# A change to a kernel

A Trainium2 kernel in raw Bass. Each change is traced through the code before it is run; then its result is given, and at the end why.

## The inputs

From the reference program:

~~~python
kernel_name = 'mk_xattn_ffn_d1_seqx_r8_9e6e47'
~~~

The reference program's inputs, by name, type and shape:

~~~text
x: float32 [16, 128, 256]
fside_S2_0: float32 [128]
ctx_2048: float32 [16, 128, 256]
L0_xattn_k: float32 [16, 256]
L0_ffn_Wg: float32 [16, 256]
L0_ffn_W1: float32 [16, 176, 256]
L0_ffn_W3: float32 [16, 176, 256]
L0_ffn_W2: float32 [16, 256, 176]
L0_ffn_Ws1: float32 [352, 256]
L0_ffn_Ws3: float32 [352, 256]
L0_ffn_Ws2: float32 [256, 352]
~~~

## The kernel

This version passes the check below. Parts that the changes do not touch are left out, as marked.

~~~python
from contextlib import ExitStack
import numpy as np
import concourse.bass as bass
from concourse import mybir
ALU = mybir.AluOpType
ACT = mybir.ActivationFunctionType
AX_X = mybir.AxisListType.X
F32 = mybir.dt.float32
BF16 = mybir.dt.bfloat16
I32 = mybir.dt.int32
U32 = mybir.dt.uint32
P = 128
B, D, L = 16, 128, 256
H, C = 16, 8
HH = H // 2
UNITS = B * D // P
LB = L // P
KV = HH * P
EPS = 1e-5
E, TOPK, G = 16, 4, 4
# ... lines 21 to 24 left out
NSH = 2
TOK = B * D
REGION = TOK + P
TILES = TOK * TOPK // P + E
ROW = L + 2 * E
SW = NSH * INTER
CHUNKS = tuple((c, min(P, SW - c)) for c in range(0, SW, P))
GT = 4
GROUPS = UNITS // GT
BATCHES = 2
TB = UNITS // BATCHES
ROUTE0 = TB + 2
# ... lines 37 to 49 stand in the diff
        def sem(name):
            return ctx.enter_context(nc.semaphore(name))
        bank = [ctx.enter_context(nc.psum_tensor(f"bank{i}", [P, 512], F32)) for i in range(8)]
        w13 = sb("w13", [P, E, LB, 2 * INTER])
        ws13 = sb("ws13", [P, LB, 2, SW])
        ws2 = sb("ws2", [P, len(CHUNKS), L])
        w2 = sb("w2", [HI, E, 2, L])
        wg = sb("wg", [P, LB, E])
        toep = sb("toep", [P, H, L])
        ctx_rep = sb("ctx_rep", [P, 2, HH, L])
        kv = sb("kv", [P, 2, LB, KV])
        prod = sb("prod", [P, 4, 2, L])
# ... lines 62 to 68 left out
        resid = sb("resid", [P, UNITS, L])
        rows = sb("rows", [P, UNITS, ROW])
        xn_tr_all = sb("xn_tr_all", [P, UNITS, LB, P])
        logits = sb("logits", [P, UNITS, E])
        st1 = sb("st1", [P, 2, 16])
        st2 = sb("st2", [P, 2, 16])
        ident = sb("ident", [P, P])
        sum_i = sb("sum_i", [P, 2, 32])
        blocks = sb("blocks", [P, P])
        skip_w = sb("skip_w", [P, 2, P])
        bias_c = sb("bias_c", [P, 2])
        neg_half = sb("neg_half", [P, 1])
        before = sb("before", [P, P], BF16)
        ones = sb("ones", [P, P], BF16)
        low = sb("low", [P, G, G])
        io_e = sb("io_e", [P, E])
        io_tok = sb("io_tok", [P, UNITS])
# ... lines 86 to 91 stand in the diff
        sel_bf = sb("sel_bf", [P, UNITS, E], BF16)
        slot_i = sb("slot_i", [P, UNITS, TOPK], I32)
# ... lines 94 to 99 stand in the diff
        late = w13[:, E - LATE:E, :, :].rearrange("p e b n -> p (e b n)")
        tmp = [late, ctx_rep[:].rearrange("p q h l -> p (q h l)")]
        wide_m = kv_flat[0:1, 2048:2048 + TILES * E].rearrange("p (t e) -> p t e", e=E)
        meta = kv_flat[0:1, 2048 + TILES * E:2048 + TILES * (E + 6)].rearrange("p (i t) -> p i t", i=6)
        tf = toep[:].rearrange("p h l -> p (h l)")
        cut = [0]
        def carve(n):
            cut[0] += n
            return tf[:, cut[0] - n:cut[0]]
        xg = [carve(ROW) for _ in range(DEPTH)]
        x_tr = [carve(L).rearrange("p (b n) -> p b n", b=LB) for _ in range(2)]
        act1 = [carve(INTER) for _ in range(2)]
        hid = [carve(INTER) for _ in range(2)]
        hid_tr = [carve(2 * P)[0:HI, :].rearrange("p (b n) -> p b n", b=2) for _ in range(2)]
        y_sb = [carve(L) for _ in range(DEPTH)]
        gate_c = [carve(2) for _ in range(DEPTH)]
        act_s = [kv_flat[:, 3 * GT * P:4 * GT * P], prod[:, 0, :, :].rearrange("p h l -> p (h l)")]
# ... lines 117 to 127 stand in the diff
        tr_ps = bank[6][:, 0:L].rearrange("p (b n) -> p b n", b=LB)
        xn_ps = bank[7][:, 0:L].rearrange("p (b n) -> p b n", b=LB)
        logit_ps = bank[7][:, 0:E]
        rank_ps = [bank[i][:, at:at + TB * E].rearrange("p (t e) -> p t e", e=E) for i, at in ((5, 256), (6, 0))]
        count_ps = bank[6][:, 256:256 + UNITS * E].rearrange("p (t e) -> p t e", e=E)
        up_ps = [bank[i][:, 0:2 * INTER] for i in (0, 1)]
        ht_ps = [bank[i][0:HI, 0:2 * P].rearrange("p (b n) -> p b n", b=2) for i in (2, 3)]
        dn_ps = [bank[i][:, 0:L] for i in (4, 5)]
        xt_ps = [bank[i][:, 0:L].rearrange("p (b n) -> p b n", b=LB) for i in (6, 7)]
        wait_taken = sem("wait_taken")
        k_in, k_zero, toep_in = sem("k_in"), sem("k_zero"), [sem(f"toep_in{n}") for n in range(4)]
        bias_in, wg_in, wsh_in, w_in = sem("bias_in"), sem("wg_in"), sem("wsh_in"), sem("w_in")
        x0_in, x_in = sem("x0_in"), [sem("x_in0"), sem("x_in1")]
        ctr_in, cn_in, cr_in = ([sem(f"{n}{q}") for q in range(2)] for n in ("ctx_tr_in", "ctx_n_in", "ctx_rep_in"))
        const = sem("const")
        skipw_ready, sums_ready = sem("skipw_ready"), sem("sums_ready")
        s1a, s1b, s1c, s1d = sem("bn1"), sem("mean1"), sem("vareps1"), sem("rstd1")
        v_ready, vc_ready, vt_ps, vt_ready = sem("v_ready"), sem("vc_ready"), sem("vt_ps"), sem("vt_ready")
        kv0_ready, kv1_ready = sem("kv0_ready"), sem("kv1_ready")
        conv_done, prod_ready, even_done, sum_done = sem("conv_done"), sem("prod_ready"), sem("even_done"), sem("sum_done")
        g_done, skip_ready, xa_ready, resid_ready = sem("g_done"), sem("skip_ready"), sem("xa_ready"), sem("resid_ready")
        s2a, s2b, s2c, s2d, s2e = sem("bn2"), sem("mean2"), sem("vareps2"), sem("rstd2"), sem("shift2")
        xn_ready, row_ready, xt_done, xnt_ready, xnt_all = (
            sem("xn_ready"), sem("row_ready"), sem("xt_done"), sem("xnt_ready"), sem("xnt_all"))
        logits_done, logits_ready = sem("logits_done"), sem("logits_ready")
        r = sem("route_step")
        counted, pad_ready = sem("counted"), sem("pad_ready")
        mx_sub, exp_done, sel_ready, rank_done, slots_ready, map_ready = (
            sem("mx_sub"), sem("exp_done"), sem("sel_ready"), sem("rank_done"), sem("slots_ready"), sem("map_ready"))
        scattered, padded = sem("scattered"), sem("padded")
        s_up, s_silu, s_hid, s_down = sem("shared_up"), sem("shared_silu"), sem("shared_hid"), sem("shared_down")
        rows_in = [sem(f"rows_in{b}") for b in range(DEPTH)]
        xtr_ps, xtr_ready, up_done, silu_done, hid_ready, ht_done, htr_ready, dn_done = (
            sem("xtr_ps"), sem("xtr_ready"), sem("up_done"), sem("silu_done"), sem("hid_ready"), sem("ht_done"),
# ... lines 162 to 171 stand in the diff
            return bass.AP(part.tensor, part.offset + P - 1, [list(part.ap[0]), [P, LB], [-1, P]])
        def at_least(eng, s, n):
            if isinstance(n, int) and n <= 0:
                return
            eng.wait_ge(s, n)
        def part(eng):
            eng.sem_inc(wait_taken, 1)
        def units(eng, step, between):
            for u in range(4):
                step(u, u % 2, u // 2 + 1 + u % 2, u == 0, False)
            with eng.Fori(2, ROUTE0 // 2) as it:
                step(it * 2, 0, it + 1, False, False)
                step(it * 2 + 1, 1, it + 2, False, False)
            for u in range(ROUTE0, UNITS):
                between(u)
                step(u, u % 2, u // 2 + 1 + u % 2, False, u == UNITS - 1)
            between(UNITS)
        def routed(eng, step):
            for t in range(2 * DEPTH):
                step(t, t % DEPTH, t // DEPTH)
            with eng.Fori(2, TILES // DEPTH - 1) as it:
                for b in range(DEPTH):
                    step(it * DEPTH + b, b, it)
            for b in range(DEPTH):
# ... lines 196 to 202 stand in the diff
                late = not (isinstance(u, int) and u < 2)
                if late:
                    sp.dma_start(resid[:, bass.ds(u, 1), :].rearrange("p a l -> p (a l)"),
                                 x_d[bass.ds(u, 1)].rearrange("a p l -> (a p) l")).then_inc(x_in[q], 16)
                    sp.wait_ge(kv0_ready, u - 1)
                    sp.wait_ge(kv1_ready, u - 1)
                if what in ("tr", None):
                    sp.dma_start(ctx_tr[:, q, :, :].rearrange("p b n -> p (b n)"),
                                 ctxt_d[bass.ds(u, 1)].rearrange("a p n -> (a p) n")).then_inc(ctr_in[q], 16)
                if late:
                    sp.wait_ge(skip_ready, u - 1)
                    sp.wait_ge(vc_ready, u - 1)
                if what in ("n", None):
                    sp.dma_start(ctx_n[:, q, :],
                                 ctx_d[bass.ds(u, 1)].rearrange("a p l -> (a p) l")).then_inc(cn_in[q], 16)
                if late:
                    sp.wait_ge(prod_ready, (u - 1) * 4)
                src = ctxr_d[bass.ds(u, 1)].rearrange("a g n -> (a g) n")
                src = src.unsqueeze(1).to_broadcast([2 * C, C, HH * L])
                if what in ("rep", None):
                    sp.dma_start(ctx_rep[:, q, :, :].rearrange("p h l -> p (h l)"), src).then_inc(cr_in[q], 16)
            def load_expert(e, landed):
                sp.dma_start(w13[:, bass.ds(e, 1), :, :].rearrange("p a b n -> p (a b n)"),
                             w13_d[:, bass.ds(e, 1), :, :].rearrange("p a b n -> p (a b n)")).then_inc(landed, 16)
                sp.dma_start(w2[:, bass.ds(e, 1), :, :].rearrange("p a b n -> p (a b n)"),
                             w2_d[:, bass.ds(e, 1), :, :].rearrange("p a b n -> p (a b n)")).then_inc(landed, 16)
            sp.dma_start(resid[:, 0:2, :], x_d[0:2].rearrange("u p l -> p u l")).then_inc(x0_in, 16)
# ... lines 230 to 235 left out
            def load_toep(q):
                for part in range(2):
                    h = q * HH + part * HH // 2
                    first = kpad_d[h:h + HH // 2, 0:L]
                    window = bass.AP(first.tensor, first.offset, [[1, P], [3 * P, HH // 2], [1, L]])
# ... lines 241 to 249 left out
            with sp.Fori(1, (E - LATE) // 2) as it:
                load(it * 2, 0)
                load_expert(it * 2, w_in)
                load(it * 2 + 1, 1)
                load_expert(it * 2 + 1, w_in)
# ... lines 255 to 257 left out
                    sp.dma_start(ws13[:], ws13_d).then_inc(wsh_in, 16)
                elif u == E - LATE + 1:
                    sp.dma_start(ws2[:, 0:2, :], ws2_d[0:2 * P].rearrange("(c p) l -> p c l", p=P)).then_inc(wsh_in, 16)
                    sp.dma_start(ws2[0:SW - 2 * P, 2, :], ws2_d[2 * P:]).then_inc(wsh_in, 16)
                else:
                    load_expert(u - (E - LATE + 2), w_in)
            sp.wait_ge(slots_ready, 1)
            with sp.Fori(E - LATE, E) as e:
                load_expert(e, w_in)
            sp.wait_ge(pad_ready, 1)
            with sp.Fori(0, E) as e:
# ... lines 269 to 274 stand in the diff
            def gather(t, b, before):
                if tail_tile(t):
                    at = sp.value_load(tile_row[0:1, t:t + 1], min_val=0, max_val=E * REGION)
                    sp.dma_start(rows[:, b, :], rows_d[bass.ds(at, P)]).then_inc(tail_in[b], 16)
                    return
                if not (isinstance(t, int) and t < DEPTH):
                    sp.wait_ge(xtr_ps, t - (DEPTH - 1))
# ... lines 282 to 311 stand in the diff
            def copy_v(u, q):
                act.wait_ge(vt_ps, u + 1)
                if not (isinstance(u, int) and u < 2):
                    act.wait_ge(kv0_ready, u - 1)
                    act.wait_ge(kv1_ready, u - 1)
                nc.scalar.activation(v_tr[:, q, :, :], tr_ps, ACT.Copy).then_inc(vt_ready, 1)
            def normal(u, q):
                act.wait_ge(s2e, u + 1)
                if not (isinstance(u, int) and u < 2):
                    act.wait_ge(xt_done, u - 1)
                part(act)
                nc.scalar.activation(xn[:, q, :], resid[:, bass.ds(u, 1), :].rearrange("p a l -> p (a l)"),
                                     ACT.Identity, bias=st2[:, q, 10:11], scale=st2[:, q, 9:10]).then_inc(xn_ready, 1)
                nc.scalar.activation(rows[:, bass.ds(u, 1), 0:L].rearrange("p a l -> p (a l)"),
                                     resid[:, bass.ds(u, 1), :].rearrange("p a l -> p (a l)"),
                                     ACT.Identity, bias=st2[:, q, 10:11], scale=st2[:, q, 9:10]).then_inc(row_ready, 1)
            def copy_xn(u, q):
                act.wait_ge(xt_done, u + 1)
                if not (isinstance(u, int) and u < 2):
                    act.wait_ge(logits_done, u - 1)
                nc.scalar.activation(xn_tr[:, q, :, :], xn_ps, ACT.Copy).then_inc(xnt_ready, 1)
                nc.scalar.activation(xn_tr_all[:, bass.ds(u, 1), :, :].rearrange("p a b n -> p (a b) n"), xn_ps,
                                     ACT.Copy).then_inc(xnt_all, 1)
            def copy_logits(u):
                act.wait_ge(logits_done, u + 1)
                part(act)
                nc.scalar.activation(logits[:, bass.ds(u, 1), :].rearrange("p a e -> p (a e)"), logit_ps,
                                     ACT.Copy).then_inc(logits_ready, 1)
            def step(u, q, landed, first, last):
                second = not (isinstance(u, int) and u < 2)
# ... lines 342 to 350 left out
            def exponentials(b):
                act.wait_ge(mx_sub, b + 1)
                nc.scalar.activation(tmp[b][:, TB * E:2 * TB * E], tmp[b][:, 0:TB * E], ACT.Exp).then_inc(exp_done, 1)
# ... lines 354 to 357 left out
            def src_tr(w, p):
                if not (isinstance(w, int) and w < 2):
# ... lines 360 to 362 left out
            def silu(w, p):
                act.wait_ge(up_done, w + 1)
                if not (isinstance(w, int) and w < 2):
                    act.wait_ge(hid_ready, w - 1)
                nc.scalar.activation(act1[p], up_ps[p][:, 0:INTER], ACT.Silu).then_inc(silu_done, 1)
            def store_y(t, p, b, before):
                act.wait_ge(dn_done, t + 1)
                at_least(act, y_sent[b], before * 16)
                nc.scalar.activation(y_sb[b], dn_ps[p], ACT.Copy).then_inc(y_ready, 1)
# ... lines 372 to 392 left out
            def routed_step(t, b, before):
                p = b % 2
                silu(t, p)
                if not (isinstance(t, int) and t == TILES - 1):
                    src_tr(t + 1, 1 - p)
                if not (isinstance(t, int) and t < 2):
                    store_y(t - 2, p, (b - 2) % DEPTH, before if b >= 2 else before - 1)
            routed(act, routed_step)
            store_y(TILES - 2, 0, DEPTH - 2, TILES // DEPTH - 1)
            store_y(TILES - 1, 1, DEPTH - 1, TILES // DEPTH - 1)
        @block.gpsimd
        def _(pool):
            n = [0]
            def done(ins):
                n[0] += 1
                ins.then_inc(const, 1)
                pool.wait_ge(const, n[0])
            nc.gpsimd.memset(zeros, 0.0).then_inc(k_zero, 1)
            done(nc.gpsimd.memset(neg_half[:], -0.5))
            done(nc.gpsimd.memset(ident[:], 0.0))
            done(nc.gpsimd.affine_select(out=ident[:], in_=ident[:], compare_op=ALU.not_equal, fill=1.0, base=0,
                                         pattern=[[-1, P]], channel_multiplier=1))
            done(nc.gpsimd.memset(sum_i[:], 0.0))
            done(nc.gpsimd.memset(blocks[:], 1.0))
            bv = blocks[:].rearrange("p (n j) -> p n j", j=C)
            done(nc.gpsimd.affine_select(out=bv, in_=bv, compare_op=ALU.is_ge, fill=0.0, base=0,
                                         pattern=[[-C, P // C], [0, C]], channel_multiplier=1))
            done(nc.gpsimd.affine_select(out=bv, in_=bv, compare_op=ALU.is_ge, fill=0.0, base=C - 1,
                                         pattern=[[C, P // C], [0, C]], channel_multiplier=-1))
# ... lines 422 to 424 left out
            def v_ctx(u, q, landed):
                pool.wait_ge(v_ready, u + 1)
                if not (isinstance(u, int) and u < 2):
                    pool.wait_ge(resid_ready, u - 1)
                pool.wait_ge(cn_in[q], landed * 16)
                nc.gpsimd.tensor_tensor(vc[:, q, :].rearrange("p (b n) -> p b n", b=LB), v_forward(q),
                                        ctx_n[:, q, :].rearrange("p (b n) -> p b n", b=LB), ALU.mult).then_inc(vc_ready, 1)
            def kv_block1(u, q, landed):
                pool.wait_ge(vt_ready, u + 1)
                if not (isinstance(u, int) and u < 2):
                    pool.wait_ge(conv_done, 4 * (u - 1))
                pool.wait_ge(ctr_in[q], landed * 16)
                nc.gpsimd.tensor_tensor(
                    kv[:, q, 1, :].rearrange("p (g i j) -> p g i j", i=C, j=C),
                    v_tr[:, q, 1, :].rearrange("p (g i) -> p g i", i=C).unsqueeze(3).to_broadcast([P, 2 * HH, C, C]),
                    ctx_tr[:, q, 1, :].rearrange("p (g j) -> p g j", j=C).unsqueeze(2).to_broadcast([P, 2 * HH, C, C]),
                    ALU.mult).then_inc(kv1_ready, 1)
            def x_work(u, q):
                pool.wait_ge(xa_ready, u + 1)
                pool.wait_ge(skip_ready, u + 1)
                rv = resid[:, bass.ds(u, 1), :].rearrange("p a l -> p (a l)")
                nc.gpsimd.tensor_tensor(rv, rv, skip[:, q, :], ALU.add).then_inc(resid_ready, 1)
# ... lines 447 to 460 left out
            def scatter(u):
                pool.wait_ge(slots_ready, u // TB + 1)
                pool.wait_ge(row_ready, u + 1)
                for k in range(TOPK):
                    pool.indirect_dma_start(
                        rows_d, bass.IndirectOffsetOnAxis(ap=slot_i[:, u, k:k + 1].bitcast(U32), axis=0),
                        rows[:, u, :], None).then_inc(scattered, 16)
            def routing_constants():
                done(nc.gpsimd.memset(ones[:], 1.0))
                done(nc.gpsimd.affine_select(out=before[:], in_=ones[:], compare_op=ALU.is_gt, fill=0.0, base=0,
                                             pattern=[[1, P]], channel_multiplier=-1))
                done(nc.gpsimd.memset(low[:], 1.0))
                done(nc.gpsimd.affine_select(out=low[:], in_=low[:], compare_op=ALU.is_gt, fill=0.0, base=0,
                                             pattern=[[1, G], [-1, G]], channel_multiplier=0))
                exact = dict(allow_small_or_imprecise_dtypes=True)
                done(nc.gpsimd.iota(io_e[:], [[1, E]], base=0, channel_multiplier=0, **exact))
                done(nc.gpsimd.iota(io_tok[:], [[P, UNITS]], base=0, channel_multiplier=1, **exact))
# ... lines 478 to 485 stand in the diff
                    routing_constants()
                if u >= SCATTER0:
                    scatter(u - SCATTER0)
            v_stats(0, 0)
            kv_block1(0, 0, 1)
            v_ctx(0, 0, 1)
            units(pool, step, between)
            x_work(UNITS - 1, 1)
# ... lines 494 to 516 stand in the diff
                return resid[:, bass.ds(u, 1), :].rearrange("p a l -> p (a l)")
            def stats1(u, q, landed):
                if isinstance(u, int) and u < 2:
                    dve.wait_ge(x0_in, 16)
                else:
                    dve.wait_ge(x_in[q], (landed - 1) * 16)
                    part(dve)
                nc.vector.bn_stats(st1[:, q, 0:6], tile(u)).then_inc(s1a, 1)
                dve.wait_ge(s1a, u + 1)
                part(dve)
                nc.vector.bn_aggr(st1[:, q, 6:8], st1[:, q, 0:6]).then_inc(s1b, 1)
                dve.wait_ge(s1b, u + 1)
                nc.vector.tensor_scalar(st1[:, q, 8:9], st1[:, q, 7:8], EPS, None, ALU.add).then_inc(s1c, 1)
            def norm1(u, q):
                dve.wait_ge(s1d, u + 1)
                if not (isinstance(u, int) and u < 2):
                    dve.wait_ge(vt_ps, u - 1)
                    dve.wait_ge(vc_ready, u - 1)
                nc.vector.tensor_scalar(v_forward(q), tile(u).rearrange("p (b n) -> p b n", b=LB), st1[:, q, 6:7], st1[:, q, 9:10],
                                        ALU.subtract, ALU.mult).then_inc(v_ready, 1)
            def kv_block0(u, q, landed):
                dve.wait_ge(ctr_in[q], landed * 16)
                dve.wait_ge(vt_ready, u + 1)
                if not (isinstance(u, int) and u < 2):
                    dve.wait_ge(conv_done, 4 * (u - 1))
                nc.vector.tensor_tensor(
                    kv[:, q, 0, :].rearrange("p (g i j) -> p g i j", i=C, j=C),
                    v_tr[:, q, 0, :].rearrange("p (g i) -> p g i", i=C).unsqueeze(3).to_broadcast([P, 2 * HH, C, C]),
                    ctx_tr[:, q, 0, :].rearrange("p (g j) -> p g j", j=C).unsqueeze(2).to_broadcast([P, 2 * HH, C, C]),
                    ALU.mult).then_inc(kv0_ready, 1)
            def product(u, q, g, landed, first):
# ... lines 548 to 553 left out
                nc.vector.tensor_tensor(prod[:, g, :, :], y_ps[g], ctx_rep[:, q, h0:h0 + 3:2, :],
                                        ALU.mult).then_inc(prod_ready, 1)
            def add_x(u, q):
                dve.wait_ge(sum_done, u + 1)
                nc.vector.tensor_tensor(tile(u), o_ps, tile(u), ALU.add).then_inc(xa_ready, 1)
            def skip_term(u, q):
                dve.wait_ge(g_done, u + 1)
                if not (isinstance(u, int) and u < 2):
                    dve.wait_ge(resid_ready, u - 1)
                nc.vector.tensor_tensor(skip[:, q, :], g_ps, ctx_n[:, q, :], ALU.mult).then_inc(skip_ready, 1)
            def stats2(u, q):
# ... lines 565 to 568 left out
                if not (isinstance(u, int) and u < 2):
# ... lines 570 to 573 left out
                nc.vector.tensor_scalar(st2[:, q, 8:9], st2[:, q, 7:8], EPS, None, ALU.add).then_inc(s2c, 1)
            def shift2(u, q):
                dve.wait_ge(s2d, u + 1)
                nc.vector.scalar_tensor_tensor(st2[:, q, 10:11], st2[:, q, 6:7], -1.0, st2[:, q, 9:10],
                                               ALU.mult, ALU.mult).then_inc(s2e, 1)
            def step(u, q, landed, first, last):
# ... lines 580 to 583 left out
                if isinstance(u, int) and u >= ROUTE0:
# ... lines 585 to 588 left out
                if first:
                    dve.wait_ge(bias_in, 16)
                    dve.wait_ge(const, C_BLOCKS)
                    for i in range(2):
                        nc.vector.tensor_scalar(skip_w[:, i, :], blocks[:], bias_c[:, i:i + 1], None, ALU.mult
                                                ).then_inc(skipw_ready, 1)
                if isinstance(u, int) and u == ROUTE0 + 3:
# ... lines 596 to 603 left out
                if isinstance(u, int) and u >= ROUTE0:
# ... lines 605 to 610 left out
            dve.wait_ge(const, C_SUM)
            for par in range(2):
                nc.vector.tensor_reduce(sum_i[:, par, 16 * par:16 * par + 16].rearrange("p (b j) -> p b j", j=C),
                                        ident[:].rearrange("p (b i j) -> p b j i", b=2, i=C), AX_X, ALU.add
# ... lines 615 to 617 left out
            def then(ins):
                n[0] += 1
                ins.then_inc(r, 1)
                dve.wait_ge(r, n[0])
            NE = TB * E
            def flat(b, i):
                return tmp[b][:, i * NE:(i + 1) * NE]
            def te(b, i):
                return flat(b, i).rearrange("p (t e) -> p t e", e=E)
# ... lines 627 to 630 left out
            def onehot(b):
                return tmp[b][:, 12 * NE:16 * NE].rearrange("p (t k e) -> p t k e", t=TB, k=TOPK)
            def wide(b):
                return tmp[b][:, 16 * NE:20 * NE]
            def tiles_of(b):
                return slice(b * TB, (b + 1) * TB)
            def less_max(b):
                lg = logits[:, tiles_of(b), :]
                mx = small(b, 0, TB)
                dve.wait_ge(logits_ready, (b + 1) * TB)
                then(nc.vector.tensor_reduce(mx, lg, AX_X, ALU.max))
                nc.vector.tensor_tensor(te(b, 0), lg, mx.unsqueeze(2).to_broadcast([P, TB, E]),
                                        ALU.subtract).then_inc(mx_sub, 1)
            def scores(b):
                total, part_of = small(b, TB, TB), small(b, 2 * TB, TB)
                dve.wait_ge(exp_done, b + 1)
                then(nc.vector.tensor_reduce(total, te(b, 1), AX_X, ALU.add))
                then(nc.vector.reciprocal(part_of, total))
                then(nc.vector.tensor_tensor(te(b, 3), te(b, 1), part_of.unsqueeze(2).to_broadcast([P, TB, E]),
                                             ALU.mult))
            def groups(b):
                best = small(b, 32, TB * G)
                then(nc.vector.tensor_reduce(best, flat(b, 3).rearrange("p (n i) -> p n i", i=GE), AX_X, ALU.max))
                gm = best.rearrange("p (t g) -> p t g", g=G)
                other = gm.unsqueeze(2).to_broadcast([P, TB, G, G])
                own = gm.unsqueeze(3).to_broadcast([P, TB, G, G])
                then(nc.vector.tensor_tensor(tgg(b, 4), other, own, ALU.is_equal))
                then(nc.vector.tensor_tensor(tgg(b, 5), other, own, ALU.is_gt))
                dve.wait_ge(const, C_ALL)
                then(nc.vector.tensor_tensor(tgg(b, 4), tgg(b, 4), low[:].unsqueeze(1).to_broadcast([P, TB, G, G]),
                                             ALU.mult))
                then(nc.vector.tensor_tensor(tgg(b, 5), tgg(b, 4), tgg(b, 5), ALU.add))
            def keep_groups(b):
                rank, top = small(b, 64, TB * G), small(b, 96, TB * G)
                then(nc.vector.tensor_reduce(rank, flat(b, 5).rearrange("p (n o) -> p n o", o=G), AX_X, ALU.add))
                then(nc.vector.tensor_scalar(top, rank, TOP_G - 0.5, None, ALU.is_lt))
                kept = top.unsqueeze(2).to_broadcast([P, TB * G, GE])
                ng = lambda i: flat(b, i).rearrange("p (n i) -> p n i", i=GE)
                then(nc.vector.tensor_tensor(ng(4), ng(3), kept, ALU.mult))
                then(nc.vector.scalar_tensor_tensor(ng(5), kept, -1.0, ng(4), ALU.add, ALU.add))
            def choose(b):
                for t in range(TB):
                    last = nc.vector.max(top8[:, b * TB + t, :], te(b, 5)[:, t, :])
                then(last)
                for t in range(TB):
                    last = nc.vector.max_index(top_i[:, b * TB + t, :], top8[:, b * TB + t, :], te(b, 5)[:, t, :])
                then(last)
            def choices(b):
                idx_f = small(b, 128, TB * TOPK).rearrange("p (t k) -> p t k", k=TOPK)
                then(nc.vector.tensor_copy(idx_f, top_i[:, tiles_of(b), 0:TOPK]))
                then(nc.vector.tensor_tensor(onehot(b), idx_f.unsqueeze(3).to_broadcast([P, TB, TOPK, E]),
                                             io_e[:].unsqueeze(1).unsqueeze(1).to_broadcast([P, TB, TOPK, E]),
                                             ALU.is_equal))
            def marks(b):
                then(nc.vector.tensor_tensor(te(b, 4), onehot(b)[:, :, 0, :], onehot(b)[:, :, 1, :], ALU.add))
                then(nc.vector.tensor_tensor(te(b, 6), onehot(b)[:, :, 2, :], onehot(b)[:, :, 3, :], ALU.add))
                then(nc.vector.tensor_tensor(te(b, 7), te(b, 4), te(b, 6), ALU.add))
                nc.vector.tensor_copy(sel_bf[:, tiles_of(b), :], te(b, 7)).then_inc(sel_ready, 1)
# ... lines 689 to 700 stand in the diff
                                             io_reg[:].unsqueeze(1).to_broadcast([P, TB, E]), ALU.add))
            def slots(b):
                wv = wide(b).rearrange("p (t k e) -> p t k e", k=TOPK, e=E)
                then(nc.vector.tensor_tensor(wv, onehot(b), te(b, 2).unsqueeze(2).to_broadcast([P, TB, TOPK, E]),
                                             ALU.mult))
                slot_f = small(b, 160, TB * TOPK)
                then(nc.vector.tensor_reduce(slot_f, wide(b).rearrange("p (n e) -> p n e", e=E), AX_X, ALU.add))
                nc.vector.tensor_copy(slot_i[:, tiles_of(b), :].rearrange("p t k -> p (t k)"), slot_f
                                      ).then_inc(slots_ready, 1)
            cnt, tiles_e = meta[:, 0, 0:E], meta[:, 0, E:2 * E]
            upto = [meta[:, 1, 0:E], meta[:, 1, E:2 * E]]
            def rows_per_expert():
                dve.wait_ge(counted, 1)
                then(nc.vector.tensor_reduce(cnt, count_ps[0:1].rearrange("p t e -> p e t"), AX_X, ALU.add))
                nc.vector.tensor_tensor(pad_at[:], cnt, io_reg[0:1, :], ALU.add).then_inc(pad_ready, 1)
            def tiles_per_expert():
                jj = wide_m[:, 0:E, :]
                then(nc.vector.tensor_tensor(jj, cnt.unsqueeze(2).to_broadcast([1, E, E]),
                                             io_j[:].unsqueeze(1).to_broadcast([1, E, E]), ALU.is_gt))
                then(nc.vector.tensor_reduce(tiles_e, jj, AX_X, ALU.add))
                then(nc.vector.tensor_copy(upto[0], tiles_e))
            def running_tiles():
                for i, sh in enumerate((1, 2, 4, 8)):
                    a, b = upto[i % 2], upto[1 - i % 2]
                    then(nc.vector.tensor_copy(b[:, 0:sh], a[:, 0:sh]))
                    then(nc.vector.tensor_tensor(b[:, sh:], a[:, sh:], a[:, 0:E - sh], ALU.add))
            def tile_owner():
                then(nc.vector.tensor_tensor(wide_m, io_t[:].unsqueeze(2).to_broadcast([1, TILES, E]),
                                             upto[0].unsqueeze(1).to_broadcast([1, TILES, E]), ALU.is_ge))
            def count_owner():
                then(nc.vector.tensor_reduce(meta[:, 2, :], wide_m, AX_X, ALU.add))
            def tiles_before():
                then(nc.vector.tensor_tensor(wide_m, wide_m, tiles_e.unsqueeze(1).to_broadcast([1, TILES, E]),
                                             ALU.mult))
            def count_before():
# ... lines 736 to 741 stand in the diff
                then(nc.vector.tensor_scalar(tile_row[:, 0:TILES], meta[:, 3, :], float(E * REGION), None, ALU.min))
            def last_send():
                holds = meta[:, 5, :]
                then(nc.vector.tensor_tensor(holds, io_t[:], upto[0][:, E - 1:E].to_broadcast([1, TILES]), ALU.is_lt))
                then(nc.vector.tensor_reduce(meta[:, 4, 0:DEPTH], holds.rearrange("p (j b) -> p b j", b=DEPTH),
                                             AX_X, ALU.add))
                then(nc.vector.tensor_scalar(tile_row[:, TILES:], meta[:, 4, 0:DEPTH], 16.0, None, ALU.mult))
            def tile_experts():
                then(nc.vector.tensor_scalar(meta[:, 5, :], meta[:, 2, :], E - 0.5, None, ALU.is_gt))
                then(nc.vector.scalar_tensor_tensor(meta[:, 3, :], meta[:, 4, :], float(-E), meta[:, 5, :],
                                                    ALU.add, ALU.mult))
                nc.vector.tensor_tensor(tile_e[:], meta[:, 3, :], meta[:, 2, :], ALU.add).then_inc(map_ready, 1)
# ... lines 754 to 772 left out
            def hidden(t, p, b):
                dve.wait_ge(silu_done, t + 1)
                if not (isinstance(t, int) and t < 2):
                    dve.wait_ge(ht_done, t - 1)
                dve.wait_ge(gate_ready, t + 1)
                nc.vector.scalar_tensor_tensor(hid[p], act1[p], gate_c[b][:, 0:1], up_ps[p][:, INTER:],
                                               ALU.mult, ALU.mult).then_inc(hid_ready, 1)
            def copy_h(w, p):
                dve.wait_ge(ht_done, w + 1)
                if not (isinstance(w, int) and w < 2):
                    dve.wait_ge(dn_done, w - 1)
                nc.vector.tensor_copy(hid_tr[p], ht_ps[p]).then_inc(htr_ready, 1)
            def hidden_shared(s):
# ... lines 786 to 790 left out
                nc.vector.tensor_tensor(hid_s[g % 2][0:rows_c, c, :], act_s[s % 2][0:rows_c, :],
                                        bank[2 * (s % 2) + 1][0:rows_c, :], ALU.mult).then_inc(s_hid, 1)
            def add_z(u):
                dve.wait_ge(s_down, u + 1)
                nc.vector.tensor_tensor(resid[:, u, :], dn_ps[u % 2], resid[:, u, :], ALU.add).then_inc(z_added, 1)
            def take(t, b, before):
# ... lines 797 to 802 left out
                if not (isinstance(t, int) and t < DEPTH):
                    dve.wait_ge(hid_ready, t + (1 - DEPTH))
                    dve.wait_ge(y_sent[b], before * 16)
                e = dve.value_load(tile_e[0:1, bass.ds(t, 1)], min_val=0, max_val=E - 1)
                nc.vector.tensor_copy(gate_c[b][:, 0:1], src[:, bass.ds(e + L, 1)]).then_inc(gate_ready, 1)
                nc.vector.tensor_copy(dest_i[b][:, 0:1], src[:, bass.ds(e + (L + E), 1)]).then_inc(dest_ready, 1)
# ... lines 809 to 853 left out
            last_send()
            tile_experts()
            hidden_shared(11)
            add_z(12)
            add_z(13)
            add_z(14)
            add_z(15)
            def routed_step(t, b, before):
                take(t, b, before)
                if not (isinstance(t, int) and t == 0):
                    copy_h(t - 1, 1 - b % 2)
# ... lines 865 to 881 stand in the diff
                pe.wait_ge(v_ready, u + 1)
                if not (isinstance(u, int) and u < 1):
                    pe.wait_ge(vt_ready, u)
                for blk in range(LB):
                    last = nc.tensor.transpose(tr_ps[:, blk, :], v[:, q, blk * P:(blk + 1) * P], ident[:])
                last.then_inc(vt_ps, 1)
            def convolve(u, q, g):
                pe.wait_ge(toep_in[2 * q + g % 2], 16)
                if g == 0:
                    pe.wait_ge(kv0_ready, u + 1)
                    pe.wait_ge(kv1_ready, u + 1)
                if not (isinstance(u, int) and u < 1):
# ... lines 894 to 901 left out
            def sums(u, par):
                pe.wait_ge(sums_ready, 2)
                pe.wait_ge(prod_ready, u * 4 + 2 + 2 * par)
                if par == 0 and not (isinstance(u, int) and u < 1):
# ... lines 906 to 910 left out
            def skip_sum(u, q):
                pe.wait_ge(skipw_ready, 2)
                pe.wait_ge(vc_ready, u + 1)
                if not (isinstance(u, int) and u < 1):
                    pe.wait_ge(skip_ready, u)
                nc.tensor.matmul(g_ps, skip_w[:, q, :], vc[:, q, :], start=True, stop=True).then_inc(g_done, 1)
            def transpose_xn(u, q):
                pe.wait_ge(xn_ready, u + 1)
                if not (isinstance(u, int) and u < 1):
# ... lines 920 to 931 left out
            def ranks(b):
                lo, hi = b * TB, (b + 1) * TB
# ... lines 934 to 939 left out
                for t in range(hi - 1):
                    to = max(t + 1, lo)
                    last = nc.tensor.matmul(rank_ps[b][:, to - lo:, :], ones[:],
                                            sel_bf[:, t:t + 1, :].to_broadcast([P, hi - to, E]),
                                            start=False, stop=t == hi - 2)
                last.then_inc(rank_done, 1)
            def step(u, q, landed, first, last):
                second = not (isinstance(u, int) and u < 2)
# ... lines 948 to 951 left out
                if isinstance(u, int) and u == ROUTE0 + 3:
# ... lines 953 to 963 left out
            pe.wait_ge(const, C_IDENT)
# ... lines 965 to 967 left out
            def up(t, p, b):
                pe.reg_load(expert_of[b], tile_e[0:1, bass.ds(t, 1)])
                e = pe.snap(expert_of[b], min_val=0, max_val=E - 1)
                if not (isinstance(t, int) and t < 2):
                    pe.wait_ge(hid_ready, t - 1)
                pe.wait_ge(xtr_ready, t + 1)
                for blk in range(LB):
                    last = nc.tensor.matmul(up_ps[p], x_tr[p][:, blk, :],
                                            w13[:, bass.ds(e, 1), blk, :].rearrange("p a n -> p (a n)"),
                                            start=blk == 0, stop=blk == LB - 1)
                last.then_inc(up_done, 1)
            def turn_h(w, p):
                pe.wait_ge(hid_ready, w + 1)
                if not (isinstance(w, int) and w < 2):
# ... lines 982 to 985 left out
            def turn_x(t, p, b, before):
# ... lines 987 to 992 left out
                if not (isinstance(t, int) and t < 2):
# ... lines 994 to 997 left out
            def up_shared(s):
# ... lines 999 to 1003 left out
                for w in range(2):
                    for blk in range(LB):
                        last = nc.tensor.matmul(
                            bank[2 * (s % 2) + w][0:rows_c, :].rearrange("p (u n) -> p u n", u=GT),
                            ws13[:, blk, w, c0:c0 + rows_c], xn_tr_all[:, GT * g:GT * (g + 1), blk, :],
                            start=blk == 0, stop=blk == LB - 1)
                last.then_inc(s_up, 1)
            def down_shared(u):
                g, i = divmod(u, GT)
                pe.wait_ge(s_hid, len(CHUNKS) * (g + 1))
                if u >= 2:
                    pe.wait_ge(z_added, u - 1)
# ... lines 1016 to 1019 left out
            def down(t, p, b):
                e = pe.snap(expert_of[b], min_val=0, max_val=E - 1)
                if not (isinstance(t, int) and t < 2):
                    pe.wait_ge(y_ready, t - 1)
                pe.wait_ge(htr_ready, t + 1)
                for c in range(2):
                    last = nc.tensor.matmul(dn_ps[p], hid_tr[p][:, c, :],
                                            w2[:, bass.ds(e, 1), c, :].rearrange("p a n -> p (a n)"),
# ... lines 1028 to 1056 left out
            pe.wait_ge(map_ready, 1)
# ... lines 1058 to 1061 left out
            pe.wait_ge(z_added, UNITS)
            def routed_step(t, b, before):
                p = b % 2
                up(t, p, b)
                if not (isinstance(t, int) and t == 0):
                    turn_h(t - 1, 1 - p)
                if not (isinstance(t, int) and t == TILES - 1):
                    turn_x(t + 1, 1 - p, (b + 1) % DEPTH, before + 1 if b == DEPTH - 1 else before)
                if not (isinstance(t, int) and t < 2):
                    down(t - 2, p, (b - 2) % DEPTH)
            routed(pe, routed_step)
            turn_h(TILES - 1, 1)
            down(TILES - 2, 0, DEPTH - 2)
            down(TILES - 1, 1, DEPTH - 1)
def kernel(x, fside_S2_0, ctx_2048, L0_xattn_k, L0_ffn_Wg, L0_ffn_W1, L0_ffn_W3, L0_ffn_W2, L0_ffn_Ws1, L0_ffn_Ws3,
# ... lines 1077 to 1101 left out
    ins = [nc.dram_tensor(n, a.shape, mybir.dt.from_np(a.dtype), kind="ExternalInput").ap() for n, a in arrays.items()]
    out = nc.dram_tensor("out", (UNITS, P, L), F32, kind="ExternalOutput").ap()
# ... lines 1104 to 1107 left out
~~~

## The check

Each version is built for the chip and then run in the instruction-level simulator with its race detector on. The run must end, and the outputs must be finite and agree with the reference within bounds. A version can fail by a data race, a semaphore race, a deadlock, NaN or inf, wrong values, a read of memory that it has not written, or a refusal by the build. The simulator fills memory that was never written with NaN and refuses most reads of bytes that still belong to an earlier tile. The race detector takes semaphore waits and drains, with what follows from them, as order. Queue order serves between TensorE's matmuls and transposes, except in the row-tile case below; on another engine it does not order a compute instruction's write after an earlier compute instruction's read, whatever the distance. It also counts as data races, when nothing orders them, two engines on one PSUM bank and 32-partition quadrant, reads included; two matmuls from different row tiles of one tiling mode into one bank and quadrant; and two Pool instructions in which different Q7 cores both read or both write the same 16 partitions, the cores being counted from each operand's start partition. A wait on an engine's compute instruction covers its earlier compute instructions. Most reads of SBUF or PSUM bytes last written under another tensor's name are refused, padding included.

## Change 1, to the kernel above

~~~diff
--- before.py
+++ after.py
@@ -37,13 +37,13 @@
 KEEP_WARM = 16
 SCATTER0 = ROUTE0 + 5
 LATE = 4
-FIN = 8
 DEPTH = 4
+OUT_CUTS = 4
 HEADS = (0, 4, 1, 5)
 def build(nc, x_d, ctx_d, ctxt_d, ctxr_d, k_d, bias_d, wg_d, w13_d, w2_d, ws13_d, ws2_d, out_d):
     kpad_d = nc.dram_tensor("kpad_scratch", (H, 3 * P), F32, kind="Internal").ap()
     rows_d = nc.dram_tensor("rows_scratch", ((E + 1) * REGION, ROW), F32, kind="Internal").ap()
-    y_d = nc.dram_tensor("y_scratch", (TOPK * TOK + 2 * E * P, L), F32, kind="Internal").ap()
+    y_d = nc.dram_tensor("y_scratch", (TOK + 2 * E * P, L), F32, kind="Internal").ap()
     with ExitStack() as ctx:
         def sb(name, shape, dt=F32):
             return ctx.enter_context(nc.sbuf_tensor(name, shape, dt))
@@ -86,6 +86,7 @@
         io_reg = sb("io_reg", [P, E])
         io_j = sb("io_j", [1, E])
         io_t = sb("io_t", [1, TILES])
+        io_sent = sb("io_sent", [1, TILES + DEPTH])
         pad_row = sb("pad_row", [P, 2, ROW])
         top8 = sb("top8", [P, UNITS, 8])
         top_i = sb("top_i", [P, UNITS, 8], U32)
@@ -94,6 +95,7 @@
         tile_e = sb("tile_e", [1, TILES], I32)
         tile_row = sb("tile_row", [1, TILES + DEPTH], I32)
         pad_at = sb("pad_at", [1, E], I32)
+        send_after = sb("send_after", [1, TILES], I32)
         skip = vc
         zeros = prod[0:H, :, :, :].rearrange("p g h l -> p (g h l)")[:, 0:P - 1]
         kv_flat = kv[:].rearrange("p q b n -> p (q b n)")
@@ -117,11 +119,6 @@
         hid_s = [mem.rearrange("p (c n) -> p c n", c=len(CHUNKS))
                  for mem in (tmp[1][:, 2560:2560 + 3 * GT * P], kv_flat[:, 0:3 * GT * P])]
         dest_i = [sb(f"dest_i{i}", [P, 1], I32) for i in range(DEPTH)]
-        fin = [mem[:, TOPK * L * i:TOPK * L * (i + 1)].rearrange("p (k l) -> p k l", k=TOPK)
-               for mem in (ctx_rep[:].rearrange("p q h l -> p (q h l)"),
-                           xn_tr_all[:].rearrange("p u b n -> p (u b n)")) for i in range(FIN // 2)]
-        fin_a, fin_b, fin_o = ([kv_flat[:, (3 * i + n) * L:(3 * i + n + 1) * L] for i in range(DEPTH)]
-                               for n in range(3))
         y_ps = [bank[i][:, :].rearrange("p (h l) -> p h l", h=2) for i in range(4)]
         o_ps = bank[4][:, 0:L]
         g_ps = bank[5][:, 0:L]
@@ -162,10 +159,9 @@
             sem("htr_ready"), sem("dn_done"))
         gate_ready, dest_ready, z_added, y_ready = sem("gate_ready"), sem("dest_ready"), sem("z_added"), sem("y_ready")
         tail_in = [sem(f"tail_in{b}") for b in range(DEPTH)]
+        sum_open = sem("sum_open")
         y_sent = [sem(f"y_sent{b}") for b in range(DEPTH)]
-        fin_in = [sem(f"fin_in{b}") for b in range(FIN)]
-        fa, fb, fc, fo = sem("fin_a"), sem("fin_b"), sem("fin_c"), sem("fin_o")
-        out_sent = [sem(f"out_sent{b}") for b in range(DEPTH)]
+        out_sent = sem("out_sent")
         block = ctx.enter_context(nc.Block())
         def v_forward(q):
             part = v[:, q, :]
@@ -196,7 +192,7 @@
                 step(TILES - DEPTH + b, b, TILES // DEPTH - 1)
         def tail_tile(t):
             return isinstance(t, int) and t > TILES - DEPTH
-        C_IDENT, C_SUM, C_BLOCKS, C_ALL = 3, 4, 7, 18
+        C_IDENT, C_SUM, C_BLOCKS, C_ALL = 3, 4, 7, 19
         @block.sync
         def _(sp):
             def load(u, q, what=None):
@@ -269,6 +265,11 @@
                 at = sp.value_load(pad_at[0:1, bass.ds(e, 1)], min_val=0, max_val=E * REGION)
                 sp.dma_start(rows_d[bass.ds(at, P)], pad_row[:, 0, :]).then_inc(padded, 16)
             sp.dma_start(rows_d[E * REGION:E * REGION + P], pad_row[:, 1, :]).then_inc(padded, 16)
+            def open_sum(u):
+                sp.wait_ge(z_added, u + 1)
+                sp.dma_start(y_d[u * P:(u + 1) * P], resid[:, u, :]).then_inc(sum_open, 16)
+            for u in range(UNITS - DEPTH):
+                open_sum(u)
             sp.wait_ge(map_ready, 1)
             sp.wait_ge(padded, 16 * (E + 1))
             sp.wait_ge(scattered, 16 * UNITS * TOPK)
@@ -282,30 +283,19 @@
                     sp.wait_ge(dest_ready, t - (DEPTH - 1))
                 at = sp.value_load(tile_row[0:1, bass.ds(t, 1)], min_val=0, max_val=E * REGION)
                 sp.dma_start(xg[b], rows_d[bass.ds(at, P)]).then_inc(rows_in[b], 16)
+                if isinstance(t, int) and t < DEPTH:
+                    open_sum(UNITS - DEPTH + t)
             routed(sp, gather)
             sends = [sp.value_load(tile_row[0:1, TILES + b:TILES + b + 1], min_val=16 * (TOPK * UNITS // DEPTH),
                                    max_val=16 * (TILES // DEPTH)) for b in range(DEPTH)]
             for b in range(DEPTH):
                 sp.wait_ge(y_sent[b], sends[b])
-            y_v = y_d[0:TOPK * TOK].rearrange("(k n) l -> n k l", k=TOPK)
-            def final(u):
-                if u >= FIN:
-                    sp.wait_ge(fa, u - FIN + 1)
-                    sp.wait_ge(fb, u - FIN + 1)
-                sp.dma_start(fin[u % FIN], y_v[u * P:(u + 1) * P]).then_inc(fin_in[u % FIN], 16)
-            def store(u):
-                sp.wait_ge(fo, u + 1)
-                sp.dma_start(out_d[u], fin_o[u % DEPTH]).then_inc(out_sent[u % DEPTH], 16)
-            for u in range(FIN):
-                sp.wait_ge(y_ready, TILES - 8 + u)
-                final(u)
-            for u in range(FIN, UNITS):
-                final(u)
-                store(u - FIN)
-            for u in range(UNITS - FIN, UNITS):
-                store(u)
+            sum_v = y_d[0:TOK].rearrange("(c p r) l -> c p (r l)", c=OUT_CUTS, p=P)
+            out_v = out_d.rearrange("u n l -> (u n) l").rearrange("(c p r) l -> c p (r l)", c=OUT_CUTS, p=P)
+            for c in range(OUT_CUTS):
+                sp.dma_start(out_v[c], sum_v[c]).then_inc(out_sent, 16)
+            sp.wait_ge(out_sent, 16 * OUT_CUTS)
             for b in range(DEPTH):
-                sp.wait_ge(out_sent[b], 16 * (UNITS // DEPTH))
                 sp.wait_ge(y_sent[b], 16 * (TILES // DEPTH))
         @block.scalar
         def _(act):
@@ -478,8 +468,10 @@
                 done(nc.gpsimd.iota(io_reg[:], [[REGION, E]], base=0, channel_multiplier=0, **exact))
                 done(nc.gpsimd.iota(io_j[:], [[P, E]], base=0, channel_multiplier=0, **exact))
                 done(nc.gpsimd.iota(io_t[:], [[1, TILES]], base=0, channel_multiplier=0, **exact))
+                done(nc.gpsimd.iota(io_sent[:], [[16, TILES // DEPTH + 1], [0, DEPTH]], base=-16,
+                                    channel_multiplier=0, **exact))
                 done(nc.gpsimd.memset(pad_row[:, :, 0:L + E], 0.0))
-                done(nc.gpsimd.iota(pad_row[:, :, L + E:], [[E * P, 2], [P, E]], base=TOPK * TOK, channel_multiplier=1,
+                done(nc.gpsimd.iota(pad_row[:, :, L + E:], [[E * P, 2], [P, E]], base=TOK, channel_multiplier=1,
                                     **exact))
             def between(u):
                 if u == ROUTE0:
@@ -494,23 +486,25 @@
             x_stats(UNITS - 1, 1)
             for u in range(UNITS + 1 - SCATTER0, UNITS):
                 scatter(u)
-            def send(t, b):
+            def send(t, b, it):
                 pool.wait_ge(y_ready, t + 1)
                 pool.wait_ge(dest_ready, t + 1)
+                if not (isinstance(t, int) and t < 2):
+                    pool.wait_ge(y_sent[(b - 2) % DEPTH], it * 16 + 16 if b >= 2 else it * 16)
+                if not (isinstance(t, int) and t < 1):
+                    sent = pool.value_load(send_after[0:1, bass.ds(t, 1)], min_val=16, max_val=16 * (TILES // DEPTH))
+                    pool.wait_ge(y_sent[(b - 1) % DEPTH], sent)
                 part(pool)
                 pool.indirect_dma_start(
                     y_d, bass.IndirectOffsetOnAxis(ap=dest_i[b][:, 0:1].bitcast(U32), axis=0),
-                    y_sb[b], None).then_inc(y_sent[b], 16)
-            with pool.Fori(0, TILES // DEPTH) as it:
+                    y_sb[b], None, compute_op=ALU.add).then_inc(y_sent[b], 16)
+            pool.wait_ge(map_ready, 1)
+            pool.wait_ge(sum_open, 16 * UNITS)
+            for b in range(DEPTH):
+                send(b, b, 0)
+            with pool.Fori(1, TILES // DEPTH) as it:
                 for b in range(DEPTH):
-                    send(it * DEPTH + b, b)
-            pool.wait_ge(z_added, UNITS)
-            for u in range(UNITS):
-                pool.wait_ge(fin_in[u % FIN], 16 * (u // FIN + 1))
-                if u >= DEPTH:
-                    pool.wait_ge(fo, u - DEPTH + 1)
-                nc.gpsimd.tensor_tensor(fin_b[u % DEPTH], fin[u % FIN][:, 3, :], resid[:, u, :],
-                                        ALU.add).then_inc(fb, 1)
+                    send(it * DEPTH + b, b, it)
         @block.vector
         def _(dve):
             def tile(u):
@@ -689,12 +683,7 @@
             def places(b):
                 out = rows[:, tiles_of(b), :]
                 then(nc.vector.tensor_tensor(out[:, :, L:L + E], te(b, 7), te(b, 3), ALU.mult))
-                then(nc.vector.scalar_tensor_tensor(te(b, 8), onehot(b)[:, :, 2, :], 2.0, onehot(b)[:, :, 1, :],
-                                                    ALU.mult, ALU.add))
-                then(nc.vector.scalar_tensor_tensor(te(b, 9), onehot(b)[:, :, 3, :], 3.0, te(b, 8), ALU.mult, ALU.add))
-                then(nc.vector.scalar_tensor_tensor(out[:, :, L + E:], te(b, 9), float(TOK),
-                                                    io_tok[:, tiles_of(b)].unsqueeze(2).to_broadcast([P, TB, E]),
-                                                    ALU.mult, ALU.add))
+                then(nc.vector.tensor_copy(out[:, :, L + E:], io_tok[:, tiles_of(b)].unsqueeze(2).to_broadcast([P, TB, E])))
             def slot_of_expert(b):
                 dve.wait_ge(rank_done, b + 1)
                 then(nc.vector.tensor_tensor(te(b, 2), rank_ps[b],
@@ -736,6 +725,10 @@
                 then(nc.vector.tensor_reduce(meta[:, 3, :], wide_m, AX_X, ALU.add))
             def first_rows():
                 then(nc.vector.tensor_tensor(meta[:, 4, :], io_t[:], meta[:, 3, :], ALU.subtract))
+                then(nc.vector.tensor_scalar(meta[:, 5, :], meta[:, 4, :], 0.5, 16.0, ALU.is_lt, ALU.mult))
+                then(nc.vector.tensor_tensor(meta[:, 5, :], meta[:, 5, :], io_sent[:, DEPTH - 1:DEPTH - 1 + TILES],
+                                             ALU.add))
+                then(nc.vector.tensor_scalar(send_after[:], meta[:, 5, :], 16.0, None, ALU.max))
                 then(nc.vector.tensor_scalar(meta[:, 5, :], meta[:, 2, :], float(REGION), None, ALU.mult))
                 then(nc.vector.scalar_tensor_tensor(meta[:, 3, :], meta[:, 4, :], float(P), meta[:, 5, :],
                                                     ALU.mult, ALU.add))
@@ -865,17 +858,6 @@
                 hidden(t, b % 2, b)
             routed(dve, routed_step)
             copy_h(TILES - 1, 1)
-            for u in range(UNITS):
-                b = u % DEPTH
-                dve.wait_ge(fin_in[u % FIN], 16 * (u // FIN + 1))
-                nc.vector.tensor_tensor(fin_a[b], fin[u % FIN][:, 0, :], fin[u % FIN][:, 1, :], ALU.add).then_inc(fc, 1)
-                dve.wait_ge(fc, u + 1)
-                nc.vector.tensor_tensor(fin_a[b], fin_a[b], fin[u % FIN][:, 2, :], ALU.add).then_inc(fa, 1)
-                dve.wait_ge(fa, u + 1)
-                dve.wait_ge(fb, u + 1)
-                if u >= DEPTH:
-                    dve.wait_ge(out_sent[b], 16 * (u // DEPTH))
-                nc.vector.tensor_tensor(fin_o[b], fin_a[b], fin_b[b], ALU.add).then_inc(fo, 1)
         @block.tensor
         def _(pe):
             def transpose_v(u, q):
~~~

### Trace

1. Hunks in order.
- Constants: FIN is removed and OUT_CUTS = 4 added; `y_d` shrinks from `TOPK * TOK + 2 * E * P` to `TOK + 2 * E * P` rows.
- SBUF: `io_sent` [1, 84] and `send_after` [1, 80] I32 are added. The views `fin`, `fin_a`, `fin_b`, `fin_o` go.
- Semaphores: `sum_open` is added, `out_sent` becomes single, and `fin_in`, `fa`, `fb`, `fc`, `fo` go. C_ALL goes from 18 to 19.
- SP: `open_sum` copies `resid` to `y_d`; the tail becomes four DRAM to DRAM copies.
- Pool: one more iota, a new pad destination base, and `send` with new waits and `compute_op=ALU.add`; the final adds go.
- DVE: `places` writes plain token numbers, `first_rows` computes `send_after`, and the final adds go.

2. Constant count. The printed `done` calls are neg_half, ident twice (3), sum_i (4), blocks three times (7), ones, before, low twice (11), io_e, io_tok (13), io_reg, io_j, io_t (16), the pad memset and the pad iota (18). The new iota makes 19, so `C_ALL = 19` agrees. `groups` waits `C_ALL`, which precedes `first_rows`; this orders `io_sent` before its reader.

3. `io_sent`: pattern `[[16, 21], [0, 4]]` gives 84 elements, equal to TILES + DEPTH = 80 + 4. Element j is 16*(j//4) - 16. The output is one flat run while the pattern has two dims. The counts agree; the Trainium skill does not say whether the dims must match. This stays a small build risk.

4. `send_after[t]` = max(16, 16*((t+3)//4) - 16 + 16*first), where first means `meta[4]` = t - tiles before the owner = 0.
- t = 1, first: 0 + 16 = 16, and tile 0 is the first send on `y_sent[0]`. Right.
- t = 4, first: 16 on `y_sent[3]`, tile 3. Right.
- t = 41, first: 44//4 = 11, 160 + 16 = 176 on `y_sent[0]`; tile 40 is its eleventh send, 176. Right.
- t = 79: at most 304 + 16 = 320 on `y_sent[2]`; tile 78 is its twentieth. The maximum bound is 320, so it fits.
- A tile that is not first waits only for tile t-5's count.

`meta[5]` is scratch here and rewritten by the following `REGION` line. `meta[4]` is read before `last_send` overwrites its first four entries. Every DVE instruction stands in `then`. Pool's `map_ready` wait covers the later `value_load`.

5. Can two accumulates overlap on one token? The Trainium skill's DMA page says a write landing between an accumulate's read and write is lost, so the completion semaphore is needed. Send t waits for tile t-2: b >= 2 uses `it * 16 + 16`, else `it * 16`. t = 2 waits `y_sent[0]` >= 16; t = 4 (it 1, b 0) waits `y_sent[2]` >= 16; t = 79 (it 19, b 3) waits `y_sent[1]` >= 320, tile 77's count. Only t-1 can then remain in flight, and where t opens another expert it is waited too. Within one expert the tokens differ, so t-1 and t touch disjoint rows.

6. Semaphore ambiguity: can two DMAs fill one `y_sent` together? Tile t+4 is sent after t+2 waited for t. One DMA at a time is in flight per semaphore, so each 16k threshold has one meaning. `sum_open` is waited only at its full 256. `out_sent` is waited only at its full 64.

7. Destinations. `places` copies `io_tok` = p + 128u, broadcast to [P, TB, E], and `open_sum` writes unit u to `y_d[u * P:(u + 1) * P]`; the numbering agrees. Pad rows of expert e use TOK + 128e + p. Unused tiles use TOK + 2048 + 128k + p. For an unused tile, `tile_experts` gives k = t - used, 0 to 15, so these tiles do not collide with each other. The largest index is TOK + 4095, inside TOK + 4096. A pad appears only in an expert's last tile and its rows are distinct. The skill's demand for unique indices within one DMA holds.

8. Initial contents. Token rows are written by all sixteen `open_sum` copies before Pool passes `sum_open` >= 256. `resid` at that point holds the result of `add_z`, since `z_added` >= u + 1 is waited; no printed instruction writes `resid` afterwards.

What of rows TOK and up? No line writes them before the accumulates. The used tiles number at most 79 of 80, so tile 79 always accumulates into pad rows. In the simulator those bytes are NaN, and the sum stays NaN. Does it reach anything? `sum_v` is `y_d[0:TOK]`, and no gather reads `y_d`. The NaN is confined to rows nobody reads. Whether the simulator objects to an accumulate's own read of its DRAM destination is not shown. This is the main exposure, and it is certain to occur if such a read is checked.

9. Engine legality: an accumulating DMA must be SWDGE, and this one is issued from Pool. Source and destination are both F32, so no cast. The sum copies are plain and issued from SP. The view `(c p r) l -> c p (r l)` splits 2048 = 4*128*4 and merges contiguous rows into [128, 1024] on both sides.

10. Deadlock: SP runs `open_sum` 0 to 11 before its `map_ready` wait. On DVE, `add_z(12)` to `add_z(15)` follow `tile_experts`; the earlier twelve are in omitted lines, but the order visible puts them before it. SP then gathers tile 0 and waits `z_added` 13. DVE reaches that after `hidden_shared(11)`, which needs PE's shared matmuls and not a later gather in the printed lines. Pool waits 256 on `sum_open`, supplied after gather 3. DVE's take of tile 4 waits for the send of tile 0, which needs gather 0 only beyond `sum_open`. Sends look backward only, so no cycle is seen.

11. Final read. SP waits `sends[b]` = 16 times the used tiles on each b, from `last_send`. That covers every accumulate into token rows; later ones touch pad rows only. The old tail's `fin_in`, `fa`, `fb` and `fo` waits vanish together with the buffers they guarded. SP waits `out_sent` >= 64 and every `y_sent[b]` >= 320 at the end, so nothing is left in flight.

12. Values: x plus shared output comes from `open_sum`, and the four gated expert rows are added to it. That equals the former five-term sum up to fp32 order.

Weighing: no race, wrong count or cycle is found. The riskiest new access is the indirect accumulate. For token rows it is closed by `pool.wait_ge(sum_open, 16 * UNITS)` and the `send_after` wait. For the never-written pad rows only the confinement to `y_d[0:TOK]` in `sum_v` helps, and a simulator that checks the accumulate's destination would refuse it as an unwritten or NaN read. The forecast is a pass, with that reservation.

Verdict before the run: it passes the check (chance of passing: 64 in 100).

### Result

The version passed the check. It also gave the right result on a Trainium2 chip.

## Why change 1 passed

A near version failed with a semaphore race:

~~~text
SemaphoreRace: Pool (I-1565) waits for semaphore $189 y_sent0 >= 1, which can be met part-way through Pool (I-1552) (incremented it to 16): on hardware the wait may pass before all of it has landed.
~~~

From that version to this one:

~~~diff
--- before.py
+++ after.py
@@ -493,5 +493,5 @@
                     pool.wait_ge(y_sent[(b - 2) % DEPTH], it * 16 + 16 if b >= 2 else it * 16)
                 if not (isinstance(t, int) and t < 1):
-                    sent = pool.value_load(send_after[0:1, bass.ds(t, 1)], min_val=1, max_val=16 * (TILES // DEPTH))
+                    sent = pool.value_load(send_after[0:1, bass.ds(t, 1)], min_val=16, max_val=16 * (TILES // DEPTH))
                     pool.wait_ge(y_sent[(b - 1) % DEPTH], sent)
                 part(pool)
@@ -729,5 +729,5 @@
                 then(nc.vector.tensor_tensor(meta[:, 5, :], meta[:, 5, :], io_sent[:, DEPTH - 1:DEPTH - 1 + TILES],
                                              ALU.add))
-                then(nc.vector.tensor_scalar(send_after[:], meta[:, 5, :], 1.0, None, ALU.max))
+                then(nc.vector.tensor_scalar(send_after[:], meta[:, 5, :], 16.0, None, ALU.max))
                 then(nc.vector.tensor_scalar(meta[:, 5, :], meta[:, 2, :], float(REGION), None, ALU.mult))
                 then(nc.vector.scalar_tensor_tensor(meta[:, 3, :], meta[:, 4, :], float(P), meta[:, 5, :],
~~~

The new sends add into `y_d`, and an accumulating DMA loses a write that lands between its read and its write (DMA skill page). Send t therefore waits for tile t-2 in full, and, where tile t opens another expert, for tile t-1 through `send_after`. Inside one expert the tokens differ, so two sends in flight touch disjoint rows.

The easiest break is the value used when no such wait is needed. For t = 1 to 4, `io_sent` contributes 16*((t+3)//4) - 16 = 0, and a tile that is not first adds nothing. The near version raised this 0 to 1 with `1.0, None, ALU.max`. Its message shows `y_sent0 >= 1`, which the send that raised it to 16 can meet part-way. Among the waits fed by `send_after`, value 1 on `y_sent0` fits only t = 1, so I-1565 is likely that wait and I-1552 the send of tile 0. The rule is in the message and the DMA page: only the full 16 means that all data landed.

The passing line `nc.vector.tensor_scalar(send_after[:], meta[:, 5, :], 16.0, None, ALU.max)` makes every threshold a multiple of 16. Token rows hold residual data first through `pool.wait_ge(sum_open, 16 * UNITS)`, and `sp.wait_ge(y_sent[b], sends[b])` guards the final read.

The trace in hindsight. Steps 5, 6 and 8 decided the forecast: waits on t-2, thresholds of whole sends, and `sum_open` before any accumulate. The floor of 16, which the near version lacks, stood in step 4's formula but its purpose was not examined.

Step 4 is false in "A tile that is not first waits only for tile t-5's count": for t = 1 to 4 the value is 16, the completion of tile t-1. Step 10 is false in "needs gather 0 only beyond sum_open": `store_y(0)` follows `silu(2)` on ScalarE, so the gather of tile 2 is needed too; no cycle results.

The result settles the doubts on the iota's flat output and on accumulating into pad rows. Step 10 placed the earlier `add_z` calls from left-out lines.

To carry over. Where a computed semaphore threshold is clamped for DMA completions, check that the clamp itself is a multiple of 16 for the first trips, where the unclamped value is 0.
